# A change to a kernel

A Trainium2 kernel in raw Bass. Each change is traced through the code before it is run; then its result is given, and at the end why.

## The inputs

From the reference program:

~~~python
kernel_name = 'mk_flamingo_gated_d1_seqx_r4_1268f4'
~~~

The reference program's inputs, by name, type and shape:

~~~text
x: float32 [32, 112, 256]
ctx_1024: float32 [32, 375, 256]
g_xattn: float32 [1]
g_ffn: float32 [1]
L0_xattn_ln_m_g: float32 [256]
L0_xattn_ln_m_b: float32 [256]
L0_xattn_ln_l_g: float32 [256]
L0_xattn_ln_l_b: float32 [256]
L0_xattn_Wq: float32 [256, 1024]
L0_xattn_Wkv: float32 [256, 2048]
L0_xattn_Wout: float32 [1024, 256]
L0_ffn_gate_w: float32 [256, 8]
L0_ffn_w1: float32 [8, 256, 1024]
L0_ffn_b1: float32 [8, 1024]
L0_ffn_w2: float32 [8, 1024, 256]
L0_ffn_b2: float32 [8, 256]
~~~

## The kernel

This version passes the check below. Parts that the changes do not touch are left out, as marked.

~~~python
import concourse.bass as bass
from concourse import mybir
from contextlib import ExitStack
F32 = mybir.dt.float32
F32R = mybir.dt.float32r
F16 = mybir.dt.float16
I32 = mybir.dt.int32
U32 = mybir.dt.uint32
ALU = mybir.AluOpType
ACT = mybir.ActivationFunctionType
AX = mybir.AxisListType
NB, LQ, LC, D = 32, 112, 375, 256
H, DH = 16, 64
LK = LC + LQ
LKP = LK + LK % 2
KD = D // 128
CT, CP = 3, LC // 3
NP = H // 2
KT = 4
INNER = H * DH
E, TOPK, F = 8, 2, 1024
EPS = 1e-5
ROWS = 256
# ... lines 24 to 26 left out
V_SCALE = 2.0 ** -23
PS = 4
# ... lines 29 to 48 left out
UNIT_NUMBER = {u: n for n, u in enumerate(UNITS)}
def attention(nc, x, ctx_in, g_x, ln_m_g, ln_m_b, ln_l_g, ln_l_b, wq, wkv, wout, gate_w, x2_out, xn_out, top_v, top_i, ident, w1, w2, peaks):
    with ExitStack() as st:
        sb = lambda name, shape, dt=F32: st.enter_context(nc.sbuf_tensor(name, shape, dt))
        sem = lambda name: st.enter_context(nc.semaphore(name))
        bank = lambda name: st.enter_context(nc.psum_tensor(name, [128, 512], F32))
        wkv_hi = sb("wkv_hi", [128, KD, 2 * INNER], F16)
        wkv_lo = sb("wkv_lo", [128, KD, 2 * INNER], F16)
        wq_hi = sb("wq_hi", [128, KD, INNER], F16)
        wq_lo = sb("wq_lo", [128, KD, INNER], F16)
        wout_hi = sb("wout_hi", [128, NP, D], F16)
        wout_lo = sb("wout_lo", [128, NP, D], F16)
        gate_sb = sb("gate_sb", [128, KD, E])
        affine = sb("affine", [128, 4, KD])
# ... lines 63 to 68 stand in the diff
        exponent = sb("att_exponent", [128, 4, 4], I32)
        scale_i = sb("att_scale_i", [128, 2, 4], I32)
        scale = scale_i[:, 0].bitcast(F32)
        inverse = scale_i[:, 1].bitcast(F32)
        undo = sb("att_undo", [128, 6])
        ctx_sb = sb("ctx_sb", [128, 2, CT, D])
        x_sb = sb("x_sb", [128, 2, D])
        norm_sb = sb("norm_sb", [128, CT + 1, D])
# ... lines 77 to 81 left out
        kv_f = sb("kv_f", [128, KD, LKP])
        kv_hi = sb("kv_hi", [128, 2, KD, LKP], F16)
        kv_lo = sb("kv_lo", [128, 2, KD, LKP], F16)
# ... lines 85 to 88 left out
        v_sb = sb("v_sb", [128, 2, KT, H, 2, DH], F16)
        p_f = sb("p_f", [128, 2, 2, 512])
        p_parts = sb("p_parts", [128, PS, 2, 2, 512], F16)
        pt_sb = sb("pt_sb", [128, PS, 16 * LQ + 16], F16)
# ... lines 93 to 98 left out
        o_parts = sb("o_parts", [128, 2, 2, INNER], F16)
        ot_sb = sb("ot_sb", [128, 2, 16 * LQ + 16], F16)
        res_sb = sb("res_sb", [128, 2, D])
        x2_sb = sb("x2_sb", [128, 2, D])
        xn_sb = sb("xn_sb", [128, 2, D])
# ... lines 104 to 106 left out
        xnt_sb = sb("xnt_sb", [128, KD, LQ])
        logits_sb = sb("logits_sb", [128, E])
        max_v = sb("max_v", [128, 8])
        max_i = sb("max_i", [128, 8], U32)
        w_part = sb("w_part", [128, 2, 512])
        scores_ps = [bank(f"scores_ps{n}") for n in range(4)]
# ... lines 113 to 122 stand in the diff
        norm_done = sem("norm_done")
        proj_done = sem("proj_done")
        kq_high = sem("kq_high"); kq_low = sem("kq_low"); v_high = sem("v_high"); v_low = sem("v_low")
        kv_affine = sem("kv_affine"); kvhi_done = sem("kvhi_done"); kvlo_done = sem("kvlo_done")
        scores_done = sem("scores_done"); max_done = sem("max_done"); bias_done = sem("bias_done"); exp_done = sem("exp_done")
        p_high = sem("p_high"); p_low = sem("p_low"); p_moved = [sem(f"p_moved{n}") for n in range(PS)]
        pv_done = sem("pv_done"); inv_done = sem("inv_done"); o_summed = sem("o_summed"); o_scaled = sem("o_scaled"); o_high = sem("o_high"); o_low = sem("o_low")
        o_moved = [sem("o_moved0"), sem("o_moved1")]
        out_done = sem("out_done"); x2_done = sem("x2_done"); stats2_done = sem("stats2_done"); rstd2_done = sem("rstd2_done")
        xn_done = sem("xn_done"); xnt_done = sem("xnt_done"); xnt_copied = sem("xnt_copied"); logits_done = sem("logits_done")
# ... lines 133 to 141 stand in the diff
        def kq_count(kind, index):
            if kind == "K":
                b, j = span(index)
                return 10 * b + j + 1 + (1 if j >= 4 else 0)
            b, h = index // 2, index % 2
            return 10 * b + (5 if h == 0 else 10)
# ... lines 148 to 154 stand in the diff
        def _(sp):
            def load(b):
                s = b % 2
# ... lines 158 to 169 stand in the diff
            for t in STEPS:
                b, j = span(t)
                for p in (t - 2, t - 1):
                    if t % 2 == 1 or not is_pair(p):
                        continue
                    s = p % PS
# ... lines 176 to 181 stand in the diff
                if ob is not None:
                    s = ob % 2
                    sp.wait_ge(o_low, 4 * ob + 4)
                    if ob >= 2:
                        sp.wait_ge(out_done, ob - 1)
                    sp.dma_start_transpose(ot_sb[:, s, 0:16 * LQ].rearrange("p (n q) -> p n q", q=LQ),
                                           o_parts[0:LQ, s].rearrange("p a n -> p (a n)")).then_inc(o_moved[s], 16)
                if j == 7 and b + 5 >= 2 and is_batch(b + 5):
                    sp.wait_ge(pool_step, subtracted(b + 3))
                    load(b + 5)
                if j == 7 and is_batch(b):
                    s = b % 2
                    if b >= 2:
                        sp.wait_ge(x2_done, b - 1)
                    sp.dma_start(res_sb[0:LQ, s], x[b]).then_inc(res_loaded[s], 16)
                if j == 1 and is_batch(b):
                    if b >= 1:
                        sp.wait_ge(peak_done, b)
                    for n, w in enumerate((w1, w2)):
# ... lines 201 to 204 left out
                        sp.dma_start(w_part[:, n], part).then_inc(part_loaded, 16)
                ob = out_batch(t, 3 * NP + 1)
                if ob is not None:
                    s = ob % 2
                    sp.wait_ge(x2_done, ob + 1)
                    sp.dma_start(x2_out[ob], x2_sb[0:LQ, s]).then_inc(stored[s], 16)
                    sp.wait_ge(xn_done, ob + 1)
                    sp.dma_start(xn_out[ob], xn_sb[0:LQ, s]).then_inc(stored[s], 16)
            for s in stored:
                sp.wait_ge(s, NB // 2 * 32)
        @block.gpsimd
        def _(pool):
            pool.memset(ident[:, :], 0.0).then_inc(pool_step, 1)
            pool.memset(half[:, :], -0.5).then_inc(pool_step, 1)
            pool.wait_ge(pool_step, 2)
            pool.affine_select(out=ident[:, :], in_=ident[:, :], compare_op=ALU.not_equal, fill=1.0, base=0,
                               pattern=[[-1, 128]], channel_multiplier=1).then_inc(pool_step, 1)
            pool.memset(kv_f[:, :, LK:LKP], 0.0).then_inc(pool_step, 1)
            pool.memset(ones[:, :], 1.0).then_inc(pool_step, 1)
            pool.memset(moments[:, :, :], 1.0).then_inc(pool_step, 1)
# ... lines 225 to 236 stand in the diff
                    pool.tensor_tensor(p_parts[0:LQ, p % PS, h, 1, 0:LK], p_f[0:LQ, p % 2, h, 0:LK], p_parts[0:LQ, p % PS, h, 0, 0:LK], ALU.subtract).then_inc(p_low, 1)
            def o_low_of(g):
                b, n = g // 4, g % 4
                pool.wait_ge(o_high, g + 1)
                pool.tensor_tensor(o_parts[0:LQ, b % 2, 1, 4 * DH * n:4 * DH * (n + 1)], o_f[0:LQ, g % 2].rearrange("p h d -> p (h d)"),
                                   o_parts[0:LQ, b % 2, 0, 4 * DH * n:4 * DH * (n + 1)], ALU.subtract).then_inc(o_low, 1)
            for t in STEPS:
# ... lines 244 to 256 left out
                if j in (4, 6) and is_batch(nb):
                    k = (j - 4) // 2
                    pool.wait_ge(kvhi_done, 2 * nb + k + 1)
                    pool.tensor_tensor(kv_lo[:, nb % 2, k], kv_f[:, k], kv_hi[:, nb % 2, k], ALU.subtract).then_inc(kvlo_done, 1)
                if t % 2 == 0 and 0 <= g < PAIRS // 2:
                    o_low_of(g)
                if j == 1 and is_batch(nb):
                    pool.wait_ge(pool_step, subtracted(nb))
                    pool.tensor_tensor(norm_sb[0:CP, 0:CT], norm_sb[0:CP, 0:CT], rstd[0:CP, 1, 0:CT, None].broadcast_to((CP, CT, D)), ALU.mult)
                    pool.tensor_tensor(norm_sb[0:LQ, CT], norm_sb[0:LQ, CT], rstd[0:LQ, 1, CT:CT + 1].broadcast_to((LQ, D)), ALU.mult).then_inc(norm_done, 1)
                nb = b + 3
                if j == 3 and is_batch(nb):
                    first = POOL_BASE + POOL_COUNT * nb
                    pool.wait_ge(moments_done, nb + 1)
                    pool.tensor_scalar(rstd[0:CP, 0, 0:CT], moments[0:CP, 0:CT, 1], EPS, None, ALU.add).then_inc(pool_step, 1)
                    pool.tensor_scalar(rstd[0:CP, 0, CT:CT + 1], moments[0:CP, CT:CT + 1, 1], 1.0 + EPS, EPS * EPS, ALU.mult, ALU.add).then_inc(pool_step, 1)
                    pool.wait_ge(pool_step, first + 2)
                    pool.tensor_tensor(rstd[0:CP, 1], rstd[0:CP, 0], half[0:CP, :], ALU.pow).then_inc(pool_step, 1)
                if j == 5 and is_batch(nb):
                    s = nb % 2
                    pool.wait_ge(pool_step, POOL_BASE + POOL_COUNT * nb + 3)
                    if nb >= 1:
# ... lines 279 to 295 stand in the diff
                    pool.tensor_tensor(rstd2[0:LQ, 0:1], moments2[0:LQ, 1:2], eps[0:LQ, 0:1], ALU.add).then_inc(rstd2_done, 1)
                    pool.wait_ge(rstd2_done, 2 * ob + 1)
# ... lines 298 to 308 stand in the diff
                    if p >= 2:
                        act.wait_ge(p_low, 2 * (p - 2) + 2)
                n = 2 * (p % 2) + h
                act.activation(p_f[0:LQ, p % 2, h, 0:LK], scores_ps[n][0:LQ, 0:LK], ACT.Exp, bias=shift[0:LQ, p // 2 % 2, n:n + 1],
                               accum_out=row_sum[0:LQ, p // 2 % 4, n:n + 1]).then_inc(exp_done, 1)
            def p_high_of(p):
                if p >= PS:
                    act.wait_ge(p_moved[p % PS], 16 * (p // PS))
                for h in range(2):
                    act.wait_ge(exp_done, 2 * p + h + 1)
                    act.activation(p_parts[0:LQ, p % PS, h, 0, 0:LK], p_f[0:LQ, p % 2, h, 0:LK], ACT.Copy).then_inc(p_high, 1)
# ... lines 320 to 330 stand in the diff
                    act.wait_ge(proj_done, done)
                    act.activation(q_hi[:, 4 * n:4 * n + 4], ps[:, 0:4 * LQ].rearrange("p (m q) -> p m q", m=4), ACT.Copy,
                                   scale=undo[:, 0:1]).then_inc(kq_high, 1)
                if t % 2 == 0 and is_pair(t - 1):
                    p_high_of(t - 1)
                ob = out_batch(t, 3 * NP + 2)
                if ob is not None:
                    act.wait_ge(xnt_done, ob + 1)
                    act.activation(xnt_sb[:, :, :], tail_ps[:, 0:KD * LQ].rearrange("p (k q) -> p k q", k=KD), ACT.Copy).then_inc(xnt_copied, 1)
                if t % 2 == 1 and is_pair(t):
                    exponential(t, 0)
                if is_pair(t + NP):
                    done, ps = unit_ready("K", t + NP)
                    act.wait_ge(proj_done, done)
                    act.activation(k_hi[:, j], ps[:, 0:LKP], ACT.Copy).then_inc(kq_high, 1)
                if j in (3, 5) and is_batch(b + 2):
                    k = (j - 3) // 2
                    act.wait_ge(kv_affine, 2 * (b + 2) + k + 1)
                    act.activation(kv_hi[:, b % 2, k], kv_f[:, k], ACT.Copy).then_inc(kvhi_done, 1)
                if is_pair(t):
                    exponential(t, t % 2)
                if is_pair(t + NP):
                    done, ps = unit_ready("V", t + NP)
                    act.wait_ge(proj_done, done)
                    c, half_ = j % KT, j // KT
                    rows = 128 if c < KT - 1 else LKP - 128 * (KT - 1)
                    if b in (-1, 0) and j == 0:
                        act.wait_ge(v_cleared, b + 2)
                    act.activation(v_sb[0:rows, (b + 1) % 2, c, 8 * half_:8 * half_ + 8, 0], ps[0:rows, :].rearrange("p (n d) -> p n d", d=DH),
                                   ACT.Copy, scale=V_SCALE).then_inc(v_high, 1)
                g = (t - LAG - 2) // 2
                if t % 2 == 0 and 0 <= g < PAIRS // 2:
                    ob, n = g // 4, g % 4
                    act.wait_ge(o_scaled, g + 1)
                    if n == 0 and ob >= 2:
                        act.wait_ge(o_moved[ob % 2], 16 * (ob // 2))
                    act.activation(o_parts[0:LQ, ob % 2, 0, 4 * DH * n:4 * DH * (n + 1)], o_f[0:LQ, g % 2].rearrange("p h d -> p (h d)"), ACT.Copy).then_inc(o_high, 1)
                if t % 2 == 0 and is_pair(t):
# ... lines 369 to 374 stand in the diff
            n_step = [0]
            def then(instruction):
# ... lines 377 to 425 stand in the diff
                dve.tensor_reduce(neg_max[0:LQ, p // 2 % 2, n:n + 1], scores_ps[n][0:LQ, 0:LK], AX.X, ALU.max, negate=True).then_inc(max_done, 1)
            def bias(p):
                n = 2 * (p % 2)
                dve.wait_ge(max_done, 2 * p + 2)
                dve.tensor_scalar(shift[0:LQ, p // 2 % 2, n:n + 2], neg_max[0:LQ, p // 2 % 2, n:n + 2], P_SHIFT, None, ALU.add).then_inc(bias_done, 1)
# ... lines 431 to 444 stand in the diff
                    done, ps = unit_ready("Q", 2 * qb + n)
                    dve.wait_ge(kq_high, kq_count("Q", 2 * qb + n))
                    dve.scalar_tensor_tensor(out=q_lo[:, 4 * n:4 * n + 4], in0=ps[:, 0:4 * LQ].rearrange("p (m q) -> p m q", m=4), scalar=undo[:, 0:1],
                                             in1=q_hi[:, 4 * n:4 * n + 4].bitcast(F32), op0=ALU.mult, op1=ALU.subtract).then_inc(kq_low, 1)
# ... lines 449 to 455 left out
                if is_pair(t + NP):
                    done, ps = unit_ready("K", t + NP)
                    dve.wait_ge(kq_high, kq_count("K", t + NP))
                    dve.tensor_tensor(k_lo[:, j], ps[:, 0:LKP], k_hi[:, j].bitcast(F32), ALU.subtract).then_inc(kq_low, 1)
                    done, ps = unit_ready("V", t + NP)
                    dve.wait_ge(v_high, t + NP + 1)
                    c, half_ = j % KT, j // KT
                    rows = 128 if c < KT - 1 else LKP - 128 * (KT - 1)
# ... lines 464 to 469 stand in the diff
                    dve.wait_ge(proj_done, done)
                    if nb >= 1:
                        dve.wait_ge(kvlo_done, 2 * nb + k - 1)
                    dve.tensor_scalar(kv_f[:, k, 0:LC], ps[:, 0:LC], affine[:, 0, k:k + 1], affine[:, 1, k:k + 1], ALU.mult, ALU.add)
                    dve.tensor_scalar(kv_f[:, k, LC:LK], ps[:, LC:LK], affine[:, 2, k:k + 1], affine[:, 3, k:k + 1], ALU.mult, ALU.add).then_inc(kv_affine, 1)
# ... lines 475 to 482 left out
                if ob is not None:
# ... lines 484 to 488 left out
                    dve.scalar_tensor_tensor(out=x2_sb[0:LQ, s], in0=tail_ps[0:LQ, 0:D], scalar=undo[0:LQ, 1:2], in1=res_sb[0:LQ, s],
                                             op0=ALU.mult, op1=ALU.add).then_inc(x2_done, 1)
# ... lines 491 to 495 left out
                if ob is not None:
                    s = ob % 2
                    dve.wait_ge(rstd2_done, 2 * ob + 2)
                    dve.tensor_scalar(xn_sb[0:LQ, s], x2_sb[0:LQ, s], moments2[0:LQ, 0:1], rstd2[0:LQ, 1:2], ALU.subtract, ALU.mult).then_inc(xn_done, 1)
                g = (t - LAG - 1) // 2
                if t % 2 == 1 and 0 <= g < PAIRS // 2:
# ... lines 502 to 506 left out
                    dve.tensor_reduce(o_sum[0:LQ, g % 2], pv_ps[0:LQ, :].rearrange("p (h a d) -> p h d a", h=4, a=2), AX.X, ALU.add).then_inc(o_summed, 1)
                if j == 1 and is_batch(nb):
                    dve.wait_ge(stats_done, (CT + 1) * (nb + 1))
                    if nb >= 1:
                        dve.wait_ge(pool_step, subtracted(nb - 1))
                    for n in range(CT + 1):
                        rows = CP if n < CT else LQ
                        last = dve.bn_aggr(moments[0:rows, n], stats[0:rows, n])
                    last.then_inc(moments_done, 1)
                if j == 5 and is_batch(b):
                    dve.wait_ge(part_loaded, 32 * (b + 1))
                    dve.tensor_reduce(peaks[:, b], w_part[:, :, :], AX.X, ALU.max, apply_absolute_value=True).then_inc(peak_done, 1)
                ob = out_batch(t, 3 * NP + 3)
                if ob is not None:
                    dve.wait_ge(logits_done, ob + 1)
                    dve.tensor_copy(logits_sb[0:LQ, :], tail_ps[0:LQ, 256:256 + E]).then_inc(logits_copied, 1)
# ... lines 523 to 526 left out
                    dve.wait_ge(top_done, 2 * ob + 1)
                    dve.max_index(max_i[0:LQ, :], max_v[0:LQ, :], logits_sb[0:LQ, :]).then_inc(top_done, 1)
                    dve.wait_ge(top_done, 2 * ob + 2)
                    dve.tensor_copy(top_v[0:LQ, ob], max_v[0:LQ, 0:TOPK])
                    dve.tensor_copy(top_i[0:LQ, ob], max_i[0:LQ, 0:TOPK])
# ... lines 532 to 541 stand in the diff
                    old, i = UNITS[n - 2]
                    if old in ("K", "Q"):
                        pe.wait_ge(kq_low, kq_count(old, i))
                    elif old == "V":
                        pe.wait_ge(v_low, i + 1)
# ... lines 547 to 549 left out
            def three(out, lhs, rhs):
                n = 0
                for k in range(KD):
                    for a, c in ((0, 0), (0, 1), (1, 0)):
                        last = nc.tensor.matmul(out, lhs(a, k), rhs(c, k), start=(n == 0), stop=(n == 3 * KD - 1))
                        n += 1
                return last
            for t in STEPS:
                b, j = span(t)
                s1 = (b + 1) % 2
                if t % 2 == 0 and is_pair(t):
# ... lines 561 to 566 left out
                    for p in (t, t + 1):
                        for n, (qq, kk) in enumerate(((q_hi, k_hi), (q_hi, k_lo), (q_lo, k_hi))):
                            for h in range(2):
                                rows = slice(64 * h, 64 * h + 64)
                                last = nc.tensor.matmul(scores_ps[2 * (p % 2) + h][0:LQ, 0:LKP], qq[rows, p % NP], kk[rows, p % NP], start=(n == 0), stop=(n == 2))
                                if n == 2:
                                    last.then_inc(scores_done, 1)
                if is_pair(t + NP):
# ... lines 575 to 581 stand in the diff
                    c_, half_ = j % KT, j // KT
                    rows = 128 if c_ < KT - 1 else LKP - 128 * (KT - 1)
# ... lines 584 to 589 stand in the diff
                    s, sv = p % PS, pb % 2
                    pe.wait_ge(p_moved[s], 16 * (p // PS + 1))
                    if pj == 0:
                        pe.wait_ge(v_low, NP * (pb + 1))
                    if p % 2 == 0 and p >= 2:
                        pe.wait_ge(o_summed, p // 2)
                    for h in range(2):
                        n = 2 * pj + h
                        at = 128 * (2 * (p % 2) + h)
                        block_of = lambda a, c: pt_sb[:, s, ((2 * h + a) * KT + c) * LQ:((2 * h + a) * KT + c) * LQ + 128]
                        for a, c in ((0, 0), (1, 0), (1, 1), (1, 2), (1, 3), (0, 1), (0, 2), (0, 3)):
                            if a == 0:
                                last = nc.tensor.matmul(pv_ps[:, at:at + 128], block_of(0, c), v_sb[:, sv, c, n].rearrange("p a d -> p (a d)"), start=(c == 0), stop=(c == KT - 1))
                            else:
                                last = nc.tensor.matmul(pv_ps[:, at:at + DH], block_of(1, c), v_sb[:, sv, c, n, 0], start=False, stop=False)
                    last.then_inc(pv_done, 1)
                ob = out_batch(t, NP + 13)
# ... lines 607 to 613 stand in the diff
                    for i in range(NP):
                        for n, (a, ww) in enumerate(((0, wout_hi), (0, wout_lo), (1, wout_hi))):
                            last = nc.tensor.matmul(tail_ps[:, 0:D], ot_sb[:, s, (NP * a + i) * LQ:(NP * a + i) * LQ + 128], ww[:, i], start=(i == n == 0), stop=(i == NP - 1 and n == 2))
                    last.then_inc(out_done, 1)
                ob = out_batch(t, 3 * NP + 1)
                if ob is not None:
                    pe.wait_ge(xn_done, ob + 1)
                    for k in range(KD):
                        last = nc.tensor.transpose(tail_ps[:, k * LQ:(k + 1) * LQ], xn_sb[0:LQ, ob % 2, k * 128:(k + 1) * 128], ident[0:LQ, 0:LQ])
# ... lines 623 to 628 stand in the diff
                    last.then_inc(logits_done, 1)
                if j in (2, 4) and is_batch(b + 2):
                    k = (j - 2) // 2
                    if k == 0:
                        pe.wait_ge(norm_done, b + 3)
                    ps = take("T", 2 * (b + 2) + k)
                    for n in range(CT):
                        nc.tensor.transpose(ps[:, n * CP:(n + 1) * CP], norm_sb[0:CP, n, k * 128:(k + 1) * 128], ident[0:CP, 0:CP])
# ... lines 637 to 644 stand in the diff
                        last = three(ps[:, m * LQ:(m + 1) * LQ], lambda a, k: (wq_hi, wq_lo)[a][:, k, i * 128:i * 128 + 128],
                                     lambda c, k: (kv_hi, kv_lo)[c][:, s1, k, LC:LK])
                    last.then_inc(proj_done, 1)
def routed_ffn(nc, g_x, w1, b1, w2, b2, x2_in, xn_in, out, y_rows, top_v, top_i, peaks):
    NTOK = NB * TOPK
    with ExitStack() as st:
        sb = lambda name, shape, dt=F32: st.enter_context(nc.sbuf_tensor(name, shape, dt))
        sem = lambda name: st.enter_context(nc.semaphore(name))
        bank = lambda name: st.enter_context(nc.psum_tensor(name, [128, 512], F32))
        KF = F // 128
        w1_hi = sb("w1_hi", [128, KD, E, F], F16)
        w1_lo = sb("w1_lo", [128, KD, E, F], F16)
        w2_hi = sb("w2_hi", [128, KF, E, D], F16)
        w2_lo = sb("w2_lo", [128, KF, E, D], F16)
        space = sb("space", [128, NB + 4, D])
        N_HALF = 2 * TILES
# ... lines 661 to 669 left out
        x2_sb, o_sb = (space[:, at:at + 8].rearrange("p (s b) d -> p s b d", s=NG) for at in (16, 24))
        stage = sb("stage", [128, 2, 2048])
        g_parts = stage[:, :, :].rearrange("p s n -> p (s n)").bitcast(F16).rearrange("p (s a m c n) -> p s a m c n", s=2, a=2, m=4, c=2)
# ... lines 673 to 675 left out
        b2_sb = sb("b2_sb", [128, E, D])
        xt_hi = sb("xt_hi", [128, 2, KD, ROWS], F16)
        xt_lo = sb("xt_lo", [128, 2, KD, ROWS], F16)
        ident2 = sb("ident2", [128, 128])
        peak = sb("peak", [128, 3])
        peak_t = sb("peak_t", [3, 1])
        peak_diag = sb("peak_diag", [3, 3])
        peak_e = sb("peak_e", [128, 3])
        exponent = sb("exponent", [128, 4, 3], I32)
        scale_i = sb("scale_i", [128, 2, 3], I32)
        scale = scale_i[:, 0].bitcast(F32)
        inverse = scale_i[:, 1].bitcast(F32)
        undo = sb("undo", [128, 2])
# ... lines 689 to 695 left out
        slot_i = sb("slot_i", [128, TOPK, NB], I32)
        high_i = sb("high_i", [128, TOPK, NB], I32)
# ... lines 698 to 710 left out
        ones = sb("ones", [128, 128])
# ... lines 712 to 774 left out
        def expert(engine, t, offset):
            at = bass.ds(t(1, offset), 1) if t.i is not None else slice(t.at + offset, t.at + offset + 1)
# ... lines 777 to 857 left out
        def _(act):
# ... lines 859 to 870 left out
            def body(t):
                if t.has(1):
                    e1 = expert(act, t, 1)
                    for m in range(4):
# ... lines 875 to 877 left out
                        for c in range(2):
                            last = act.activation(g_sb[:, m % 2, c], h_ps[m][:, c * ROWS:c * ROWS + ROWS], ACT.Gelu,
# ... lines 880 to 883 left out
        def _(dve):
            n_step = [0]
            def then(instruction):
                n_step[0] += 1
                instruction.then_inc(step, 1)
                dve.wait_ge(step, n_step[0])
# ... lines 890 to 897 left out
            L = slice(0, LQ)
# ... lines 899 to 927 left out
            for e in range(E):
                last = dve.tensor_scalar(onehot[L, e], top_f[L, :, :], float(e), None, ALU.is_equal)
# ... lines 930 to 933 left out
            flat = lambda a: a.rearrange("p e b -> p (e b)")
# ... lines 935 to 942 left out
            for e in range(E):
                last = dve.tensor_tensor_scan(slot[L, e], ones[L, 0:NB], total[L, e], slot_start[L, e:e + 1], ALU.mult, ALU.add)
# ... lines 945 to 948 left out
            for k in range(TOPK):
                last = dve.tensor_tensor(picked[L, k], slot[L, :, :], onehot[L, :, k], ALU.mult)
            then(last)
            for k in range(TOPK):
                last = dve.tensor_reduce(slot_f[L, k], picked[L, k].rearrange("p e b -> p b e"), AX.X, ALU.add)
# ... lines 954 to 1037 left out
        def _(pe):
# ... lines 1039 to 1048 left out
            for k in range(TOPK):
                for h in range(2):
# ... lines 1051 to 1053 left out
                    for b in range(NB // 2):
                        last = nc.tensor.matmul(small_ps[:, n * N_HALF:(n + 1) * N_HALF], low_hot[0:LQ, k, h * NB // 2 + b], high_hot[0:LQ, k, h * NB // 2 + b],
# ... lines 1056 to 1061 left out
            def body(t):
                if t.has(1):
# ... lines 1064 to 1066 left out
                    for m in range(4):
                        if t.at >= 0:
                            pe.wait_ge(gelu_done, t(4, m + 1))
                        for c in range(2):
                            f = (m * 2 + c) * 128
                            for k in range(KD):
                                for n, (a, b) in enumerate(PARTS):
                                    last = nc.tensor.matmul(h_ps[m][:, c * ROWS:c * ROWS + ROWS], (w1_hi, w1_lo)[a][:, k, bass.ds(e1, 1), f:f + 128].rearrange("p o f -> p (o f)"),
                                                            (xt_hi, xt_lo)[b][:, s1, k], start=(k == n == 0), stop=(k == KD - 1 and n == 2))
                        last.then_inc(h_done, 1)
                if t.has(2):
# ... lines 1078 to 1080 left out
                    for k in range(KD):
                        for a in range(2):
                            last = nc.tensor.transpose(xt_ps[:, k * ROWS + a * 128:k * ROWS + a * 128 + 128], x_sb[:, t.at % 2, a, k * 128:k * 128 + 128], ident2[:, :])
                    last.then_inc(xt_done, 1)
                if t.has(0):
# ... lines 1086 to 1089 left out
                    for r in range(2):
                        for m in range(4):
                            if r == 0:
                                pe.wait_ge(g_ready, t(4, m + 1))
                            for c in range(2):
                                for n, (a, b) in enumerate(PARTS):
                                    last = nc.tensor.matmul(y_ps[s][:, r * D:r * D + D], (g_hi, g_lo)[a][:, s, m, c, r * 128:r * 128 + 128],
# ... lines 1097 to 1110 left out
            ident = inner.enter_context(nc.sbuf_tensor("ident", [128, 128], F32))
# ... lines 1112 to 1134 left out
~~~

## The check

Each version is built for the chip and then run in the instruction-level simulator with its race detector on. The run must end, and the outputs must be finite and agree with the reference within bounds. A version can fail by a data race, a semaphore race, a deadlock, NaN or inf, wrong values, a read of memory that it has not written, or a refusal by the build. The simulator fills memory that was never written with NaN and refuses most reads of bytes that still belong to an earlier tile.

## Change 1, to the kernel above

~~~diff
--- before.py
+++ after.py
@@ -63,6 +63,7 @@
         tanh_g = sb("tanh_g", [128, 1])
         ones = sb("att_ones", [8, 128])
         peak = sb("att_peak", [128, 5])
+        peak_kv = sb("att_peak_kv", [128, 4])
         peak_t = sb("att_peak_t", [5, 1])
         peak_diag = sb("att_peak_diag", [5, 5])
         peak_e = sb("att_peak_e", [128, 5])
@@ -113,10 +114,10 @@
         proj_ps = [bank("proj_ps0"), bank("proj_ps1")]
         pv_ps = bank("pv_ps")
         tail_ps = bank("tail_ps")
-        w_loaded = sem("w_loaded"); wq_loaded = sem("wq_loaded"); wout_loaded = sem("wout_loaded"); small_loaded = sem("small_loaded")
+        w_loaded = [sem(f"w_loaded{n}") for n in range(4)]; wq_loaded = sem("wq_loaded"); wout_loaded = sem("wout_loaded"); small_loaded = sem("small_loaded"); tanh_loaded = sem("att_tanh_loaded"); gate_loaded = sem("gate_loaded")
         part_loaded = sem("part_loaded"); peak_done = sem("peak_done"); set_up = sem("set_up"); tanh_done = sem("tanh_done")
         scale_step = sem("scale_step"); peaks_moved = sem("att_peaks_moved"); scales_ready = sem("att_scales_ready")
-        w_high = sem("att_w_high"); w_ready = sem("w_ready"); v_cleared = sem("v_cleared")
+        w_high = sem("att_w_high"); w_ready = sem("w_ready"); v_cleared = sem("v_cleared"); parts_cleared = sem("parts_cleared")
         ctx_loaded = [sem("ctx_loaded0"), sem("ctx_loaded1")]
         res_loaded = [sem("res_loaded0"), sem("res_loaded1")]
         stats_done = sem("stats_done"); moments_done = sem("moments_done"); pool_step = sem("pool_step")
@@ -133,9 +134,14 @@
         logits_copied = sem("logits_copied"); top_done = sem("top_done"); stored = [sem("stored0"), sem("stored1")]
         block = st.enter_context(nc.Block())
         v_flat = v_sb[:, :, :, :, :, :].rearrange("p a b c e d -> p (a b c e d)").bitcast(F32)
-        stage = v_flat[:, 0:KD * 2 * INNER].rearrange("p (k n) -> p k n", k=KD)
+        stage = p_parts[:, :, :, :, :].rearrange("p s h a n -> p (s h a n)").bitcast(F32).rearrange("p (k n) -> p k n", k=KD)
         stage_q = v_flat[:, KD * 2 * INNER:KD * 3 * INNER].rearrange("p (k n) -> p k n", k=KD)
-        stage_out = v_flat[:, KD * 3 * INNER:KD * 3 * INNER + NP * D].rearrange("p (j n) -> p j n", j=NP)
+        stage_out = pt_sb[:, :, :].rearrange("p s n -> p (s n)").bitcast(F32)[:, 0:NP * D].rearrange("p (j n) -> p j n", j=NP)
+        CHUNK = 512
+        KV_CHUNKS = (0, INNER, CHUNK, INNER + CHUNK)
+        kv_chunk = lambda a, n: a[:, :, KV_CHUNKS[n]:KV_CHUNKS[n] + CHUNK]
+        q_chunk = lambda a, n: a[:, :, n * CHUNK:(n + 1) * CHUNK]
+        W_TURN = {"kv0": 1, "kv1": 2, "kv2": 3, "q0": 4, "kv3": 5, "q1": 6, "out": 7}
         def unit_ready(kind, index):
             n = UNIT_NUMBER[kind, index]
             return n + 1, proj_ps[n % 2]
@@ -148,7 +154,7 @@
         def out_batch(t, step):
             b, j = span(t - step)
             return b if j == 0 and is_batch(b) else None
-        POOL_BASE, POOL_COUNT = 7 + PS + 2, 4
+        POOL_BASE, POOL_COUNT = 7 + 1, 4
         def subtracted(b):
             return POOL_BASE + POOL_COUNT * (b + 1)
         @block.sync
@@ -158,12 +164,8 @@
                 sp.dma_start(ctx_sb[0:CP, s], ctx_in[b].rearrange("(t p) d -> p t d", p=CP)).then_inc(ctx_loaded[s], 16)
                 sp.dma_start(x_sb[0:LQ, s], x[b]).then_inc(ctx_loaded[s], 16)
             load(0)
-            for k in range(KD):
-                sp.dma_start(stage[:, k], wkv[k * 128:(k + 1) * 128]).then_inc(w_loaded, 16)
-            for n, a in enumerate((ln_m_g, ln_m_b, ln_l_g, ln_l_b)):
-                sp.dma_start(affine[:, n, :], a.rearrange("(k p) -> p k", p=128), allow_slow_non_contiguous=True).then_inc(small_loaded, 16)
-            sp.dma_start(tanh_g[:, :], g_x.partition_broadcast(128)).then_inc(small_loaded, 16)
-            sp.dma_start(gate_sb[:, :, :], gate_w.rearrange("(k p) e -> p k e", p=128)).then_inc(small_loaded, 16)
+            for n in range(4):
+                sp.dma_start(kv_chunk(stage, n), kv_chunk(wkv.rearrange("(k p) n -> p k n", p=128), n)).then_inc(w_loaded[n], 16)
             sp.dma_start(stage_q, wq.rearrange("(k p) n -> p k n", p=128)).then_inc(wq_loaded, 16)
             sp.dma_start(stage_out, wout.rearrange("(j p) n -> p j n", p=128)).then_inc(wout_loaded, 16)
             load(1)
@@ -176,6 +178,8 @@
                     sp.wait_ge(p_low, 2 * p + 2)
                     if p >= PS:
                         sp.wait_ge(pv_done, p - PS + 1)
+                    if p == 0:
+                        sp.wait_ge(w_ready, W_TURN["out"])
                     sp.dma_start_transpose(pt_sb[:, s, 0:16 * LQ].rearrange("p (n q) -> p n q", q=LQ),
                                            p_parts[0:LQ, s].rearrange("p h a n -> p (h a n)")).then_inc(p_moved[s], 16)
                 ob = out_batch(t, NP + 5)
@@ -225,12 +229,10 @@
             pool.memset(eps[:, :], EPS).then_inc(pool_step, 1)
             pool.wait_ge(pool_step, 7)
             pool.sem_inc(set_up, 1)
-            for s in range(PS):
-                pool.memset(p_parts[0:LQ, s, :, :, LK:512], 0.0).then_inc(pool_step, 1)
-            pool.memset(pt_sb[:, :, 16 * LQ:], 0.0).then_inc(pool_step, 1)
             pool.memset(ot_sb[:, :, 16 * LQ:], 0.0).then_inc(pool_step, 1)
             pool.wait_ge(pool_step, POOL_BASE)
-            pool.sem_inc(set_up, 1)
+            pool.memset(v_sb[96:128, 0, KT - 1], 0.0).then_inc(v_cleared, 1)
+            pool.wait_ge(v_cleared, 1)
             def p_low_of(p):
                 for h in range(2):
                     pool.wait_ge(p_high, 2 * p + h + 1)
@@ -279,17 +281,19 @@
                         pool.wait_ge(kv_affine, 2 * nb)
                     pool.tensor_tensor(norm_sb[0:CP, 0:CT], ctx_sb[0:CP, s], moments[0:CP, 0:CT, 0:1].broadcast_to((CP, CT, D)), ALU.subtract)
                     pool.tensor_tensor(norm_sb[0:LQ, CT], x_sb[0:LQ, s], moments[0:LQ, CT, 0:1].broadcast_to((LQ, D)), ALU.subtract).then_inc(pool_step, 1)
-                if t == -NP - 1:
-                    pool.wait_ge(w_ready, 2)
-                    pool.wait_ge(kvlo_done, 2)
-                    pool.memset(v_sb[96:128, 0, KT - 1], 0.0).then_inc(v_cleared, 1)
-                    pool.wait_ge(v_cleared, 1)
                 if t == -1:
-                    pool.wait_ge(w_ready, 4)
+                    pool.wait_ge(w_ready, W_TURN["q1"])
                     pool.wait_ge(kvlo_done, 4)
                     pool.wait_ge(pool_step, subtracted(2))
+                    for s in range(PS):
+                        pool.memset(p_parts[0:LQ, s, :, :, LK:512], 0.0).then_inc(parts_cleared, 1)
+                    pool.wait_ge(parts_cleared, PS)
                     pool.memset(v_sb[96:128, 1, KT - 1], 0.0).then_inc(v_cleared, 1)
                     pool.wait_ge(v_cleared, 2)
+                if t == 0:
+                    pool.wait_ge(w_ready, W_TURN["out"])
+                    pool.memset(pt_sb[:, :, 16 * LQ:], 0.0).then_inc(parts_cleared, 1)
+                    pool.wait_ge(parts_cleared, PS + 1)
                 ob = out_batch(t, NP + 15)
                 if ob is not None:
                     pool.wait_ge(stats2_done, 2 * ob + 2)
@@ -298,11 +302,26 @@
                     pool.tensor_tensor(rstd2[0:LQ, 1:2], rstd2[0:LQ, 0:1], half[0:LQ, 0:1], ALU.pow).then_inc(rstd2_done, 1)
         @block.scalar
         def _(act):
-            act.wait_ge(small_loaded, 16 * 6)
+            for n, a in enumerate((ln_m_g, ln_m_b, ln_l_g, ln_l_b)):
+                act.dma_start(affine[:, n, :], a.rearrange("(k p) -> p k", p=128), allow_slow_non_contiguous=True).then_inc(small_loaded, 16)
+            act.dma_start(tanh_g[:, :], g_x.partition_broadcast(128)).then_inc(tanh_loaded, 16)
+            act.dma_start(gate_sb[:, :, :], gate_w.rearrange("(k p) e -> p k e", p=128)).then_inc(gate_loaded, 16)
+            act.wait_ge(tanh_loaded, 16)
             act.activation(tanh_g[:, :], tanh_g[:, :], ACT.Tanh).then_inc(tanh_done, 1)
-            act.wait_ge(scales_ready, 1)
-            for k in range(KD):
-                act.activation(wkv_hi[:, k], stage[:, k], ACT.Copy, scale=scale[:, 0:1]).then_inc(w_high, 1)
+            def weight_high(turn):
+                if turn == "kv0":
+                    act.wait_ge(scales_ready, 1)
+                if turn == "q0":
+                    act.wait_ge(scales_ready, 2)
+                if turn == "out":
+                    act.wait_ge(scales_ready, 3)
+                    act.activation(wout_hi[:, :, :], stage_out, ACT.Copy, scale=scale[:, 2:3]).then_inc(w_high, 1)
+                elif turn[0] == "q":
+                    n = int(turn[1])
+                    act.activation(q_chunk(wq_hi, n), q_chunk(stage_q, n), ACT.Copy, scale=scale[:, 1:2]).then_inc(w_high, 1)
+                else:
+                    n = int(turn[2])
+                    act.activation(kv_chunk(wkv_hi, n), kv_chunk(stage, n), ACT.Copy, scale=scale[:, 0:1]).then_inc(w_high, 1)
             def exponential(p, h):
                 if h == 0:
                     act.wait_ge(bias_done, p + 1)
@@ -320,11 +339,11 @@
             for t in STEPS:
                 b, j = span(t)
                 qb = b if j == 0 else b + 1
-                if t == -NP - 2:
-                    act.activation(wq_hi[:, :, :], stage_q, ACT.Copy, scale=scale[:, 1:2]).then_inc(w_high, 1)
-                    act.activation(wout_hi[:, :, :], stage_out, ACT.Copy, scale=scale[:, 2:3]).then_inc(w_high, 1)
+                if t == -2 * NP + 2:
+                    weight_high("kv0")
+                    weight_high("kv1")
                 if t == 0:
-                    act.wait_ge(set_up, 2)
+                    act.wait_ge(parts_cleared, PS)
                 if j in (0, 4) and is_batch(qb):
                     n = 1 if j == 0 else 0
                     done, ps = unit_ready("Q", 2 * qb + n)
@@ -369,6 +388,9 @@
                     exponential(t, 1)
                 if t % 2 == 1 and is_pair(t - 1):
                     p_high_of(t - 1)
+                for turn, at in (("kv2", -8), ("q0", -6), ("kv3", -6), ("q1", -4), ("out", -2)):
+                    if t == at:
+                        weight_high(turn)
         @block.vector
         def _(dve):
             dve.wait_ge(set_up, 1)
@@ -377,49 +399,74 @@
                 n_step[0] += 1
                 instruction.then_inc(scale_step, 1)
                 dve.wait_ge(scale_step, n_step[0])
-            def weight_scales():
-                flat = lambda a: a.rearrange("p k n -> p (k n)")
-                dve.wait_ge(small_loaded, 16 * 6)
+            def largest(turn, first, last):
+                at = slice(first, last)
+                dve.wait_ge(peaks_moved, 4 * turn + 2)
+                then(dve.tensor_reduce(peak_t[0:last - first, :], tail_ps[0:last - first, 0:128], AX.X, ALU.max))
+                then(dve.tensor_scalar(peak_diag[0:last - first, at], ident[0:last - first, 0:last - first], peak_t[0:last - first, :], None, ALU.mult))
+                dve.sem_inc(peaks_moved, 1)
+            def power(turn, first, last):
+                at = slice(first, last)
+                dve.wait_ge(peaks_moved, 4 * turn + 4)
+                then(dve.tensor_copy(peak_e[:, at], tail_ps[:, 128:128 + last - first]))
+                if turn == 0:
+                    then(dve.scalar_tensor_tensor(out=peak_e[:, 3:4], in0=peak_e[:, 3:4], scalar=16.0, in1=peak_e[:, 4:5], op0=ALU.mult, op1=ALU.add))
+                    at = slice(3, 4)
+                then(dve.tensor_scalar(exponent[:, 0, at], peak_e[:, at].bitcast(I32), 23, None, ALU.arith_shift_right))
+                then(dve.tensor_scalar(exponent[:, 1, at], exponent[:, 0, at], -1.0, 268.0, ALU.mult, ALU.add))
+                then(dve.tensor_scalar(exponent[:, 2, at], exponent[:, 1, at], 156.0, None, ALU.min))
+                then(dve.tensor_scalar(exponent[:, 3, at], exponent[:, 2, at], -1.0, 254.0, ALU.mult, ALU.add))
+                then(dve.tensor_scalar(scale_i[:, :, at], exponent[:, 2:4, at], float(2 ** 23), None, ALU.mult))
+            def input_peaks():
+                dve.wait_ge(small_loaded, 16 * 4)
                 dve.tensor_reduce(peak[:, 3:4], affine[:, 0:4:2, :], AX.XY, ALU.max, apply_absolute_value=True)
-                dve.tensor_reduce(peak[:, 4:5], affine[:, 1:4:2, :], AX.XY, ALU.max, apply_absolute_value=True)
-                dve.wait_ge(w_loaded, 32)
-                dve.tensor_reduce(peak[:, 0:1], flat(stage), AX.X, ALU.max, apply_absolute_value=True)
+                then(dve.tensor_reduce(peak[:, 4:5], affine[:, 1:4:2, :], AX.XY, ALU.max, apply_absolute_value=True))
+                dve.sem_inc(peaks_moved, 1)
+            def input_scale():
+                largest(0, 3, 5)
+                power(0, 3, 5)
+                then(dve.tensor_scalar(affine[:, :, :].rearrange("p a k -> p (a k)"), affine[:, :, :].rearrange("p a k -> p (a k)"), scale[:, 3:4], None, ALU.mult))
+            def kv_scale():
+                for n in range(4):
+                    dve.wait_ge(w_loaded[n], 16)
+                    last = dve.tensor_reduce(peak_kv[:, n:n + 1], kv_chunk(stage, n), AX.XY, ALU.max, apply_absolute_value=True)
+                then(last)
+                then(dve.tensor_reduce(peak[:, 0:1], peak_kv[:, :], AX.X, ALU.max))
+                dve.sem_inc(peaks_moved, 1)
+                largest(1, 0, 1)
+                power(1, 0, 1)
+                dve.sem_inc(scales_ready, 1)
+            def q_peak():
                 dve.wait_ge(wq_loaded, 16)
-                dve.tensor_reduce(peak[:, 1:2], flat(stage_q), AX.X, ALU.max, apply_absolute_value=True)
-                dve.wait_ge(wout_loaded, 16)
-                then(dve.tensor_reduce(peak[:, 2:3], flat(stage_out), AX.X, ALU.max, apply_absolute_value=True))
+                then(dve.tensor_reduce(peak[:, 1:2], stage_q, AX.XY, ALU.max, apply_absolute_value=True))
                 dve.sem_inc(peaks_moved, 1)
-                dve.wait_ge(peaks_moved, 2)
-                then(dve.tensor_reduce(peak_t[:, :], tail_ps[0:5, 0:128], AX.X, ALU.max))
-                then(dve.tensor_scalar(peak_diag[:, :], ident[0:5, 0:5], peak_t[:, :], None, ALU.mult))
-                dve.sem_inc(peaks_moved, 1)
-                dve.wait_ge(peaks_moved, 4)
-                then(dve.tensor_copy(peak_e[:, :], tail_ps[:, 128:133]))
-                then(dve.scalar_tensor_tensor(out=peak_e[:, 3:4], in0=peak_e[:, 3:4], scalar=16.0, in1=peak_e[:, 4:5], op0=ALU.mult, op1=ALU.add))
-                then(dve.tensor_scalar(exponent[:, 0], peak_e[:, 0:4].bitcast(I32), 23, None, ALU.arith_shift_right))
-                then(dve.tensor_scalar(exponent[:, 1], exponent[:, 0], -1.0, 268.0, ALU.mult, ALU.add))
-                then(dve.tensor_scalar(exponent[:, 2], exponent[:, 1], 156.0, None, ALU.min))
-                then(dve.tensor_scalar(exponent[:, 3], exponent[:, 2], -1.0, 254.0, ALU.mult, ALU.add))
-                then(dve.tensor_scalar(scale_i[:, :, :], exponent[:, 2:4], float(2 ** 23), None, ALU.mult))
-                dve.sem_inc(scales_ready, 1)
-                then(dve.tensor_scalar(affine[:, :, :].rearrange("p a k -> p (a k)"), affine[:, :, :].rearrange("p a k -> p (a k)"), scale[:, 3:4], None, ALU.mult))
+            def q_scale():
+                power(2, 1, 2)
                 then(dve.tensor_tensor(undo[:, 2:3], inverse[:, 3:4], inverse[:, 0:1], ALU.mult))
-                then(dve.tensor_scalar(undo[:, 3:4], undo[:, 2:3], inverse[:, 2:3], 1.0 / V_SCALE, ALU.mult, ALU.mult))
                 then(dve.tensor_scalar(undo[:, 4:5], undo[:, 2:3], inverse[:, 3:4], float(DH) ** -0.5, ALU.mult, ALU.mult))
                 then(dve.tensor_scalar(undo[:, 0:1], undo[:, 4:5], inverse[:, 1:2], None, ALU.mult))
+                dve.sem_inc(scales_ready, 1)
+            def out_peak():
+                dve.wait_ge(wout_loaded, 16)
+                then(dve.tensor_reduce(peak[:, 2:3], stage_out, AX.XY, ALU.max, apply_absolute_value=True))
+                dve.sem_inc(peaks_moved, 1)
+            def out_scale():
+                power(3, 2, 3)
+                then(dve.tensor_scalar(undo[:, 3:4], undo[:, 2:3], inverse[:, 2:3], 1.0 / V_SCALE, ALU.mult, ALU.mult))
                 dve.wait_ge(tanh_done, 1)
                 then(dve.tensor_scalar(undo[:, 1:2], undo[:, 3:4], tanh_g[:, :], None, ALU.mult))
                 dve.sem_inc(scales_ready, 1)
-            def split_kv_weights():
-                for k in range(KD):
-                    dve.wait_ge(w_high, k + 1)
-                    dve.scalar_tensor_tensor(out=wkv_lo[:, k], in0=stage[:, k], scalar=scale[:, 0:1], in1=wkv_hi[:, k], op0=ALU.mult, op1=ALU.subtract).then_inc(w_ready, 1)
-            def split_q_weights():
-                dve.wait_ge(w_high, 3)
-                dve.scalar_tensor_tensor(out=wq_lo[:, :, :], in0=stage_q, scalar=scale[:, 1:2], in1=wq_hi[:, :, :], op0=ALU.mult, op1=ALU.subtract).then_inc(w_ready, 1)
-            def split_out_weights():
-                dve.wait_ge(w_high, 4)
-                dve.scalar_tensor_tensor(out=wout_lo[:, :, :], in0=stage_out, scalar=scale[:, 2:3], in1=wout_hi[:, :, :], op0=ALU.mult, op1=ALU.subtract).then_inc(w_ready, 1)
+            def weight_low(turn):
+                dve.wait_ge(w_high, W_TURN[turn])
+                if turn == "out":
+                    out, in0, n, in1 = wout_lo[:, :, :], stage_out, 2, wout_hi[:, :, :]
+                elif turn[0] == "q":
+                    half_ = int(turn[1])
+                    out, in0, n, in1 = q_chunk(wq_lo, half_), q_chunk(stage_q, half_), 1, q_chunk(wq_hi, half_)
+                else:
+                    c = int(turn[2])
+                    out, in0, n, in1 = kv_chunk(wkv_lo, c), kv_chunk(stage, c), 0, kv_chunk(wkv_hi, c)
+                dve.scalar_tensor_tensor(out=out, in0=in0, scalar=scale[:, n:n + 1], in1=in1, op0=ALU.mult, op1=ALU.subtract).then_inc(w_ready, 1)
             def maximum(p, h):
                 n = 2 * (p % 2) + h
                 dve.wait_ge(scores_done, 2 * p + h + 1)
@@ -431,14 +478,15 @@
             for t in STEPS:
                 b, j = span(t)
                 nb = b + 2
+                if t == -3 * NP:
+                    input_peaks()
                 if t == -3 * NP + 2:
-                    weight_scales()
+                    input_scale()
+                    kv_scale()
                 if t == -NP - 3:
-                    split_kv_weights()
-                if t == -NP + 2:
-                    split_q_weights()
-                if t == -2:
-                    split_out_weights()
+                    weight_low("kv0")
+                    weight_low("kv1")
+                    q_peak()
                 qb = b if j == 0 else b + 1
                 if j in (0, 4) and is_batch(qb):
                     n = 1 if j == 0 else 0
@@ -464,6 +512,19 @@
                     v_of = lambda a: v_sb[0:rows, (b + 1) % 2, c, 8 * half_:8 * half_ + 8, a]
                     dve.scalar_tensor_tensor(out=v_of(1), in0=ps[0:rows, :].rearrange("p (n d) -> p n d", d=DH), scalar=V_SCALE, in1=v_of(0),
                                              op0=ALU.mult, op1=ALU.subtract).then_inc(v_low, 1)
+                for turn, at in (("kv2", -8), ("q0", -6), ("kv3", -6), ("q1", -4), ("out", -1)):
+                    if t == at:
+                        if turn == "q0":
+                            q_scale()
+                        if turn == "out":
+                            out_scale()
+                        weight_low(turn)
+                if t == -8:
+                    largest(2, 1, 2)
+                if t == -5:
+                    out_peak()
+                if t == -3:
+                    largest(3, 2, 3)
                 if j in (2, 4) and is_batch(nb):
                     k = (j - 2) // 2
                     done, ps = unit_ready("T", 2 * nb + k)
@@ -532,10 +593,16 @@
         @block.tensor
         def _(pe):
             pe.wait_ge(set_up, 1)
-            pe.wait_ge(peaks_moved, 1)
-            nc.tensor.transpose(tail_ps[0:5, 0:128], peak[:, :], ident[:, :]).then_inc(peaks_moved, 1)
-            pe.wait_ge(peaks_moved, 3)
-            nc.tensor.matmul(tail_ps[:, 128:133], ones[0:5, :], peak_diag[:, :], start=True, stop=True).then_inc(peaks_moved, 1)
+            def turn_peaks(turn, first, last):
+                pe.wait_ge(peaks_moved, 4 * turn + 1)
+                nc.tensor.transpose(tail_ps[0:last - first, 0:128], peak[:, first:last], ident[:, :]).then_inc(peaks_moved, 1)
+            def spread_peaks(turn, first, last):
+                pe.wait_ge(peaks_moved, 4 * turn + 3)
+                nc.tensor.matmul(tail_ps[:, 128:128 + last - first], ones[0:last - first, :], peak_diag[0:last - first, first:last],
+                                 start=True, stop=True).then_inc(peaks_moved, 1)
+            for turn, first, last in ((0, 3, 5), (1, 0, 1)):
+                turn_peaks(turn, first, last)
+                spread_peaks(turn, first, last)
             def take(kind, index):
                 n = UNIT_NUMBER[kind, index]
                 if n >= 2:
@@ -575,7 +642,9 @@
                     if j == 0:
                         pe.wait_ge(kvlo_done, 2 * (b + 1) + 2)
                         if b == -1:
-                            pe.wait_ge(w_ready, 2)
+                            pe.wait_ge(w_ready, W_TURN["kv1"])
+                    if b == -1 and j == 4:
+                        pe.wait_ge(w_ready, W_TURN["kv3"])
                     ps = take("K", t + NP)
                     three(ps[:, 0:LKP], lambda a, k: (wkv_hi, wkv_lo)[a][:, k, j * 128:j * 128 + 128],
                           lambda c, k: (kv_hi, kv_lo)[c][:, s1, k]).then_inc(proj_done, 1)
@@ -584,6 +653,14 @@
                     ps = take("V", t + NP)
                     three(ps[0:rows, :], lambda a, k: (kv_hi, kv_lo)[a][:, s1, k, c_ * 128:c_ * 128 + rows],
                           lambda c, k: (wkv_hi, wkv_lo)[c][:, k, INNER + half_ * 512:INNER + half_ * 512 + 512]).then_inc(proj_done, 1)
+                if t == -8:
+                    turn_peaks(2, 1, 2)
+                if t == -7:
+                    spread_peaks(2, 1, 2)
+                if t == -4:
+                    turn_peaks(3, 2, 3)
+                if t == -2:
+                    spread_peaks(3, 2, 3)
                 p = t - LAG
                 if is_pair(p):
                     pb, pj = span(p)
@@ -607,7 +684,7 @@
                 if ob is not None:
                     s = ob % 2
                     if ob == 0:
-                        pe.wait_ge(w_ready, 4)
+                        pe.wait_ge(w_ready, W_TURN["out"])
                     pe.wait_ge(o_moved[s], 16 * (ob // 2 + 1))
                     if ob >= 1:
                         pe.wait_ge(logits_copied, ob)
@@ -623,6 +700,8 @@
                     last.then_inc(xnt_done, 1)
                 ob = out_batch(t, 3 * NP + 2)
                 if ob is not None:
+                    if ob == 0:
+                        pe.wait_ge(gate_loaded, 16)
                     pe.wait_ge(xnt_copied, ob + 1)
                     for k in range(KD):
                         last = nc.tensor.matmul(tail_ps[0:LQ, 256:256 + E], xnt_sb[:, k], gate_sb[:, k], start=(k == 0), stop=(k == KD - 1))
@@ -637,8 +716,8 @@
                     nc.tensor.transpose(ps[:, LC:LK], norm_sb[0:LQ, CT, k * 128:(k + 1) * 128], ident[0:LQ, 0:LQ]).then_inc(proj_done, 1)
                 if j in (3, 7) and is_batch(b + 1):
                     n = (j - 3) // 4
-                    if b == -1 and n == 0:
-                        pe.wait_ge(w_ready, 3)
+                    if b == -1:
+                        pe.wait_ge(w_ready, W_TURN[f"q{n}"])
                     ps = take("Q", 2 * (b + 1) + n)
                     for m in range(4):
                         i = 4 * n + m
~~~

### Trace

1. Inventory of the diff.
- A new `peak_kv` [128, 4] buffer, 16 bytes a partition.
- `w_loaded` becomes four semaphores; `tanh_loaded`, `gate_loaded` and `parts_cleared` are new.
- `stage` moves from `v_sb` to `p_parts`, and `stage_out` moves to `pt_sb`. Chunk helpers and `W_TURN` (1 to 7) appear.
- `POOL_BASE` goes from 13 to 8.
- SP loads four kv chunks. The small loads move to ACT. Transpose p == 0 gains a wait on `w_ready` 7.
- Pool: the `p_parts` and `pt_sb` memsets move to t=-1 and t=0, and the first `v_cleared` memset moves to setup.
- ACT: `weight_high` runs at t=-14 (kv0, kv1), then -8, -6, -6, -4, -2, at the end of the loop body.
- DVE: scales are split into four turns. `weight_low` runs at t=-11, then -8, -6, -6, -4, -1, after the V section.
- PE: `turn_peaks` and `spread_peaks` run for turns 0 and 1 up front, turn 2 at t=-8/-7 and turn 3 at t=-4/-2. `w_ready` waits are renumbered, and a `gate_loaded` wait is added.

2. Sizes. `p_parts` has 4*2*2*512 = 8192 F16 = 4096 F32, and KD*2*INNER = 4096, so `stage` fits exactly. `pt_sb` has 4*1808 = 7232 F16 = 3616 F32 against NP*D = 2048. `stage_q` covers F32 4096..6143 of `v_sb`, which is slot 1, c = 0 and 1. The four kv chunks begin at 0, 1024, 512 and 1536, cover 2048 columns and do not overlap.

3. Pool count. Seven increments precede the `ot_sb` memset, which makes 8. `POOL_BASE` = 7 + 1 matches. The removed second `set_up` increment had one printed waiter, `act.wait_ge(set_up, 2)`, and it is replaced by `parts_cleared`.

4. Does the `p_parts` memset at t=-1 overtake readers of `stage`? Pool waits for `w_ready` 6. DVE issues the lows in the order kv0, kv1, kv2, q0, kv3, q1, so 6 covers every kv chunk, and each low waited for its `w_high`. ACT waits for `parts_cleared` 4 at t=0 before writing any p part. The order holds.

5. Can V writes hit `stage_q`? Slot 0 (t=-8..-1) holds no staging now. Slot 1 starts at t=0, where ACT waits for `v_cleared` 2, which Pool gives only after `w_ready` 6. That closes it. The memset of `v_sb[96:128, 0, 3]` also touches no staged bytes, and the first V waits for `v_cleared` 1.

6. Can `pt_sb` be overwritten while `stage_out` is still read? Transpose 0 waits for `w_ready` 7, and the tail memset waits for the same value. Only Pool waits for `parts_cleared` 5. PE reads the tail through `p_moved`, which follows `p_low`, a Pool increment. The call site of `p_low_of` is in omitted lines, so its place relative to t=0 is not visible.

7. Peak handshake. Each turn adds four to `peaks_moved`: DVE peak, PE transpose, DVE diagonal, PE matmul.
- Turn 0 ends at 4 and turn 1 at 8.
- Turn 2: `q_peak` at t=-11 gives 9, PE t=-8 gives 10, DVE `largest` t=-8 gives 11, PE t=-7 gives 12. `power(2)` at t=-6 waits for 12.
- Turn 3: `out_peak` t=-5 gives 13, PE t=-4 gives 14, DVE t=-3 gives 15, PE t=-2 gives 16. `power(3)` waits for 16 at t=-1.
- Operands for turn 1 are `peak_t[0:1]` and `ident[0:1, 0:1]`, all from partition 0.

8. `scales_ready` has three increments: `kv_scale` (1), `q_scale` (2) and `out_scale` (3). Where do ACT and DVE stand at each?
- kv0: ACT waits for 1 at the start of t=-14; DVE gives it at t=-22. Fine.
- q0: ACT waits for 2 at the end of its t=-6 body. DVE gives it in its t=-6 body, after the K and V sections. Those need ACT's K and V copies of index 2, which ACT issued earlier in t=-6. Fine.
- out: ACT waits for 3 at the end of its t=-2 body, from `("out", -2)` and `act.wait_ge(scales_ready, 3)`. DVE gives it only at t=-1, from `("out", -1)`, inside `out_scale()`.

9. What must DVE pass before reaching `out_scale()` at t=-1? The loop over turns stands after the K and V sections. With t + NP = 7, `is_pair(7)` holds. DVE first runs `dve.wait_ge(kq_high, kq_count("K", t + NP))`. With b=0, j=7 the count is 7 + 1 + 1 = 9. ACT's `kq_high` increments up to the end of t=-2 are K0..K6 (7) and Q0 at t=-4 (1), so 8. The ninth is the K7 copy, `act.activation(k_hi[:, j], ...)`, in ACT's t=-1 body.

10. Could something else supply it? The printed increments of `kq_high` are all on ACT, one per K or Q unit, and `kq_count` agrees with that number. Q1 is issued at t=0, later still. `dve.wait_ge(v_high, t + NP + 1)` needs 8, and V7 is also ACT's t=-1 work. The ScalarE queue is strict FIFO (the Trainium skill, PSUM page), and the waits stand in the instruction stream, so ACT cannot reach K7 past the unmet `scales_ready` wait.

11. The cycle is closed. ACT at the end of t=-2 holds at `scales_ready` >= 3 with value 2. DVE at t=-1 holds at `kq_high` >= 9 with value 8. Each waits for an instruction placed behind the other's wait. No timing alters this, because every value is fixed by program order.

12. Can anything fail before this? `gate_loaded` is waited on before the first logits matmul, and `tanh_loaded` before the Tanh. The four affine loads share `small_loaded`, but it is waited on only at its full 64. The `tail_ps` columns used by turns 2 and 3 come before any output projection, and `maximum` has not begun. PE reads K weights after `w_ready` 2 at t=-8 and 5 at t=-4, and lows kv2, q0 and kv3 are issued by t=-6. For Q, n=0 waits for 4 at t=-5 and n=1 for 6 at t=-1; both lows come from DVE at t=-6 and t=-4. No earlier stop shows.

13. Weighing. The buffer moves are guarded by the `w_ready` and `parts_cleared` waits. The one certain fault is the pairing of `("out", -2)` on ACT with `("out", -1)` on DVE, where ACT's wait on `scales_ready` 3 lies ahead of the K7 copy that DVE needs before it can give 3. The forecast is a deadlock during warm-up, before the first scores.

Verdict before the run: it deadlocks (chance of passing: 3 in 100).

### Result

The version deadlocked.

~~~text
DeadlockException: Deadlock detected!
simulate(): machine quiescent with 53 timeline(s) still parked — deadlock:
  core 0 I-12628: parked on SemWait { wait: SyncWait { sync_type: semaphore, id: 130, ant_name: Some("kq_low"), wait_mode: sem_ge_imm, wait_value: Some(9), wait_reg: None }, receive_overhead_ns: 29 }
  core 0 I-12645: 
~~~

## Trying a fix

Steps 8 to 11 found it; the printed wait, `kq_low` >= 9, is PE's Q1 `take` after the missing K7 low. The message is cut after I-12645. Repair: ACT's "out" turn must follow its t=-1 K7 and V7 copies; its own table entry alone suffices.

~~~diff
--- before.py
+++ after.py
@@ -389,5 +389,5 @@
                 if t % 2 == 1 and is_pair(t - 1):
                     p_high_of(t - 1)
-                for turn, at in (("kv2", -8), ("q0", -6), ("kv3", -6), ("q1", -4), ("out", -2)):
+                for turn, at in (("kv2", -8), ("q0", -6), ("kv3", -6), ("q1", -4), ("out", -1)):
                     if t == at:
                         weight_high(turn)
~~~

ACT now issues the K7 and V7 copies before it waits for `scales_ready` 3. DVE passes both, gets `peaks_moved` 16 from PE's t=-2, gives 3, and only then waits for `w_high` 7. All counts and turn numbers stay. Pool's t=0 wait for `w_ready` 7 follows. The remaining risk is a fault hidden behind the deadlock: the reused `p_parts` and `pt_sb` bytes, or the order of `p_low_of` in left-out lines. Chance of passing: 85 in 100.

The patched version passed the check.

The run confirms the cure: the cycle is gone and the added wait stays. The patched version was not run on a chip. The `pt_sb` and `p_parts` hand-overs passed too. ACT's "out" split moves one step later. "must follow" is false: DVE's `("out", -1)` entry, `out_scale()` included, could move to -2 instead, untried. Naming Q1's `take` guesses at the left-out `UNITS`; the printed PE order makes it likely. The step numbers also take the left-out `STEPS` and `span` to count up by one in groups of `NP`; the printed wait for 9 fits that.

## Why change 1 failed

The rule comes from the code: each engine's stream is in order, so no wait may stand ahead of an increment that its own giver needs first. The skill's PSUM page gives strict FIFO queues for ScalarE and VectorE, so a chip would hang too. Before the change `weight_scales()` made every scale at t=-22, ahead of the first K unit, so ACT's `wout_hi` copy had nothing later to wait for.

The trace in hindsight. Steps 8 to 11 decided it, and the run of the patched version bears them out. Step 6 left the place of the `p_low_of` call open because its lines are left out. That place is still not visible, but the patched version ran past the `pt_sb` and `p_parts` hand-overs, with the tail memset at t=0, and the check found no fault in them. The forecast's worry about a fault behind the deadlock did not come true.

To carry over. When work that engines hand to one another is spread over the steps of a software pipeline, check for each hand-off that the giver reaches its increment without needing anything that stands behind the taker's wait. Here a consumer placed one step before its producer was enough to close a cycle through `kq_high`.
